# Rescheduling the last fed tile's shared-expert work, and the early weight splits, around the end of the attention pipeline

A Trainium2 kernel in raw Bass, reviewed for correctness before it was run.

## The reference

~~~python
import numpy as np
import jax
import jax.numpy as jnp
def _softmax(x, axis=-1):
    return jax.nn.softmax(x, axis=axis)
def _gelu(x):
    return jax.nn.gelu(x, approximate=True)
def _silu(x):
    return jax.nn.silu(x)
def _sigmoid(x):
    return jax.nn.sigmoid(x)
def _layernorm(x, axis=-1, eps=1e-05):
    m = jnp.mean(x, axis=axis, keepdims=True)
    v = jnp.var(x, axis=axis, keepdims=True)
    return (x - m) / jnp.sqrt(v + eps)
def _scatter_add(tgt, idx, src, axis=0):
    return tgt.at[idx].add(src)
def _segment_sum(src, seg, n):
    return jax.ops.segment_sum(src, seg, n)
kernel_name = 'mk_seq_preln_d1_jaxref_r4_7b0c52'
def setup_inputs(seed: int=0):
    np.random.seed(seed)
    _w = jnp.asarray
    def _L0_attn_setup():
        import jax, jax.numpy as jnp
        import numpy as np
        HID = 256
        NH = 4
        HD = HID // NH
        KS = 4
        C = 64
        EPS = 1e-05
        B = 4
        L = 1024
        def _causal_dwconv(x, w):
            xc = jnp.moveaxis(x, 1, 2)
            y = jax.lax.conv_general_dilated(xc, w, window_strides=(1,), padding=[(w.shape[-1] - 1, 0)], dimension_numbers=('NCH', 'OIH', 'NCH'), feature_group_count=w.shape[0])
            return jnp.moveaxis(jax.nn.silu(y), 1, 2)
        def _forward(x, Wq, Wk, Wv, Wb, conv_q, conv_k, conv_v, g, Wo):
            Bx, Lx, _ = x.shape
            N = Lx // C
            q = _causal_dwconv(x @ Wq, conv_q).reshape(Bx, Lx, NH, HD)
            k = _causal_dwconv(x @ Wk, conv_k).reshape(Bx, Lx, NH, HD)
            v = _causal_dwconv(x @ Wv, conv_v).reshape(Bx, Lx, NH, HD)
            q = q / jnp.linalg.norm(q, axis=-1, keepdims=True)
            k = k / jnp.linalg.norm(k, axis=-1, keepdims=True)
            beta = jax.nn.sigmoid(x @ Wb)
            Q = q.reshape(Bx, N, C, NH, HD)
            K = k.reshape(Bx, N, C, NH, HD)
            V = v.reshape(Bx, N, C, NH, HD)
            bta = beta.reshape(Bx, N, C, NH, 1)
            Kb = K * bta
            Vb = V * bta
            A = jnp.einsum('bnihd,bnjhd->bnij', Kb, K)
            T0 = jnp.eye(C, dtype=x.dtype) - jnp.tril(A, -1)
            col = jnp.arange(C)
            def body(i, T):
                row = jax.lax.dynamic_slice_in_dim(T, i, 1, axis=2)[:, :, 0]
                acc = jnp.einsum('bnj,bnjc->bnc', row, T)
                new_row = jnp.where(col < i, row + acc, row)
                return jax.lax.dynamic_update_slice_in_dim(T, new_row[:, :, None, :], i, axis=2)
            T = jax.lax.fori_loop(1, C, body, T0)
            W = jnp.einsum('bnij,bnjhd->bnihd', T, Kb)
            U = jnp.einsum('bnij,bnjhd->bnihd', T, Vb)
            def chunk_step(S, inp):
                q_i, k_i, w_i, u0 = inp
                Sd = jnp.diagonal(S, axis1=-2, axis2=-1)
                u_i = u0 - w_i * Sd[:, None]
                o_inter = q_i * Sd[:, None]
                A_i = jnp.tril(jnp.einsum('bchd,bchd->bc', q_i, k_i))
                o_intra = A_i[:, :, None, None] * u_i
                S = S + jnp.einsum('bchd,bche->bhde', k_i, u_i)
                return (S, o_inter + o_intra)
            xs = tuple((jnp.moveaxis(a, 1, 0) for a in (Q, K, W, U)))
            S0 = jnp.zeros((Bx, NH, HD, HD), x.dtype)
            S, O = jax.lax.scan(chunk_step, S0, xs)
            o = jnp.moveaxis(O, 0, 1).reshape(Bx, Lx, NH, HD)
            o = o * jax.lax.rsqrt(jnp.mean(o * o, axis=-1, keepdims=True) + EPS) * g
            out = o.reshape(Bx, Lx, NH * HD) @ Wo
            return (out, S)
        def _reference_tuple_inner(x, Wq, Wk, Wv, Wb, conv_q, conv_k, conv_v, g, Wo):
            return _forward(x, Wq, Wk, Wv, Wb, conv_q, conv_k, conv_v, g, Wo)
        key = jax.random.key(seed)
        ks = jax.random.split(key, 9)
        return {'x': jax.random.normal(ks[0], (B, L, HID), jnp.float32), 'Wq': jax.random.normal(ks[1], (HID, HID), jnp.float32) * 0.02, 'Wk': jax.random.normal(ks[2], (HID, HID), jnp.float32) * 0.02, 'Wv': jax.random.normal(ks[3], (HID, HID), jnp.float32) * 0.02, 'Wb': jax.random.normal(ks[4], (HID, NH), jnp.float32) * 0.02, 'conv_q': jax.random.normal(ks[5], (HID, 1, KS), jnp.float32) * 0.5, 'conv_k': jax.random.normal(ks[6], (HID, 1, KS), jnp.float32) * 0.5, 'conv_v': jax.random.normal(ks[7], (HID, 1, KS), jnp.float32) * 0.5, 'g': jnp.ones((HD,), jnp.float32), 'Wo': jax.random.normal(ks[8], (HID, HID), jnp.float32) * 0.02}
    _L0_attn_in = _L0_attn_setup()
    def _L0_ffn_setup():
        import jax, jax.numpy as jnp
        import numpy as np
        D = 256
        F = 4 * D
        E = 8
        NS = 2
        TOP_K = 2
        B, S = (2, 256)
        key = jax.random.key(seed)
        ks = jax.random.split(key, 7)
        w = 1.0 / np.sqrt(D)
        wf = 1.0 / np.sqrt(F)
        return {'x': jax.random.normal(ks[0], (B, S, D), jnp.float32), 'centroids': jax.random.normal(ks[1], (E, D), jnp.float32) * w, 'routing_bias': jnp.zeros((E,), jnp.float32), 'Wfc_r': jax.random.normal(ks[2], (E, F, D), jnp.float32) * w, 'Wproj_r': jax.random.normal(ks[3], (E, D, F), jnp.float32) * wf, 'Wfc_sh': jax.random.normal(ks[4], (NS, F, D), jnp.float32) * w, 'Wproj_sh': jax.random.normal(ks[5], (NS, D, F), jnp.float32) * wf}
    _L0_ffn_in = _L0_ffn_setup()
    _d = {'L0_attn_x': _L0_attn_in['x'], 'L0_attn_Wq': _L0_attn_in['Wq'], 'L0_attn_Wk': _L0_attn_in['Wk'], 'L0_attn_Wv': _L0_attn_in['Wv'], 'L0_attn_Wb': _L0_attn_in['Wb'], 'L0_attn_conv_q': _L0_attn_in['conv_q'], 'L0_attn_conv_k': _L0_attn_in['conv_k'], 'L0_attn_conv_v': _L0_attn_in['conv_v'], 'L0_attn_g': _L0_attn_in['g'], 'L0_attn_Wo': _L0_attn_in['Wo'], 'L0_ffn_centroids': _L0_ffn_in['centroids'], 'L0_ffn_routing_bias': _L0_ffn_in['routing_bias'], 'L0_ffn_Wfc_r': _L0_ffn_in['Wfc_r'], 'L0_ffn_Wproj_r': _L0_ffn_in['Wproj_r'], 'L0_ffn_Wfc_sh': _L0_ffn_in['Wfc_sh'], 'L0_ffn_Wproj_sh': _L0_ffn_in['Wproj_sh']}
    _x0 = _d['L0_attn_x']
    _d['L0_attn_x'] = jax.random.normal(jax.random.fold_in(jax.random.key(seed), 1), (2, 2048, 256), dtype=_x0.dtype)
    del _x0
    return _d
def reference(L0_attn_x, L0_attn_Wq, L0_attn_Wk, L0_attn_Wv, L0_attn_Wb, L0_attn_conv_q, L0_attn_conv_k, L0_attn_conv_v, L0_attn_g, L0_attn_Wo, L0_ffn_centroids, L0_ffn_routing_bias, L0_ffn_Wfc_r, L0_ffn_Wproj_r, L0_ffn_Wfc_sh, L0_ffn_Wproj_sh):
    def _L0_attn_ref(x, Wq, Wk, Wv, Wb, conv_q, conv_k, conv_v, g, Wo):
        import jax, jax.numpy as jnp
        import numpy as np
        HID = 256
        NH = 4
        HD = HID // NH
        KS = 4
        C = 64
        EPS = 1e-05
        B = 4
        L = 1024
        def _causal_dwconv(x, w):
            xc = jnp.moveaxis(x, 1, 2)
            y = jax.lax.conv_general_dilated(xc, w, window_strides=(1,), padding=[(w.shape[-1] - 1, 0)], dimension_numbers=('NCH', 'OIH', 'NCH'), feature_group_count=w.shape[0])
            return jnp.moveaxis(jax.nn.silu(y), 1, 2)
        def _forward(x, Wq, Wk, Wv, Wb, conv_q, conv_k, conv_v, g, Wo):
            Bx, Lx, _ = x.shape
            N = Lx // C
            q = _causal_dwconv(x @ Wq, conv_q).reshape(Bx, Lx, NH, HD)
            k = _causal_dwconv(x @ Wk, conv_k).reshape(Bx, Lx, NH, HD)
            v = _causal_dwconv(x @ Wv, conv_v).reshape(Bx, Lx, NH, HD)
            q = q / jnp.linalg.norm(q, axis=-1, keepdims=True)
            k = k / jnp.linalg.norm(k, axis=-1, keepdims=True)
            beta = jax.nn.sigmoid(x @ Wb)
            Q = q.reshape(Bx, N, C, NH, HD)
            K = k.reshape(Bx, N, C, NH, HD)
            V = v.reshape(Bx, N, C, NH, HD)
            bta = beta.reshape(Bx, N, C, NH, 1)
            Kb = K * bta
            Vb = V * bta
            A = jnp.einsum('bnihd,bnjhd->bnij', Kb, K)
            T0 = jnp.eye(C, dtype=x.dtype) - jnp.tril(A, -1)
            col = jnp.arange(C)
            def body(i, T):
                row = jax.lax.dynamic_slice_in_dim(T, i, 1, axis=2)[:, :, 0]
                acc = jnp.einsum('bnj,bnjc->bnc', row, T)
                new_row = jnp.where(col < i, row + acc, row)
                return jax.lax.dynamic_update_slice_in_dim(T, new_row[:, :, None, :], i, axis=2)
            T = jax.lax.fori_loop(1, C, body, T0)
            W = jnp.einsum('bnij,bnjhd->bnihd', T, Kb)
            U = jnp.einsum('bnij,bnjhd->bnihd', T, Vb)
            def chunk_step(S, inp):
                q_i, k_i, w_i, u0 = inp
                Sd = jnp.diagonal(S, axis1=-2, axis2=-1)
                u_i = u0 - w_i * Sd[:, None]
                o_inter = q_i * Sd[:, None]
                A_i = jnp.tril(jnp.einsum('bchd,bchd->bc', q_i, k_i))
                o_intra = A_i[:, :, None, None] * u_i
                S = S + jnp.einsum('bchd,bche->bhde', k_i, u_i)
                return (S, o_inter + o_intra)
            xs = tuple((jnp.moveaxis(a, 1, 0) for a in (Q, K, W, U)))
            S0 = jnp.zeros((Bx, NH, HD, HD), x.dtype)
            S, O = jax.lax.scan(chunk_step, S0, xs)
            o = jnp.moveaxis(O, 0, 1).reshape(Bx, Lx, NH, HD)
            o = o * jax.lax.rsqrt(jnp.mean(o * o, axis=-1, keepdims=True) + EPS) * g
            out = o.reshape(Bx, Lx, NH * HD) @ Wo
            return (out, S)
        def _reference_tuple_inner(x, Wq, Wk, Wv, Wb, conv_q, conv_k, conv_v, g, Wo):
            return _forward(x, Wq, Wk, Wv, Wb, conv_q, conv_k, conv_v, g, Wo)
        return _reference_tuple_inner(x, Wq, Wk, Wv, Wb, conv_q, conv_k, conv_v, g, Wo)[0]
    def _L0_ffn_ref(x, centroids, routing_bias, Wfc_r, Wproj_r, Wfc_sh, Wproj_sh):
        import jax, jax.numpy as jnp
        import numpy as np
        D = 256
        F = 4 * D
        E = 8
        NS = 2
        TOP_K = 2
        B, S = (2, 256)
        raw = jnp.einsum('bsd,ed->bse', x, centroids)
        routing_scores = jax.nn.sigmoid(raw)
        balanced = jax.nn.sigmoid(raw + routing_bias)
        _, top_idx = jax.lax.top_k(balanced, TOP_K)
        gathered = jnp.take_along_axis(routing_scores, top_idx, axis=-1)
        top_w = jax.nn.softmax(gathered, axis=-1)
        combine = jnp.sum(jax.nn.one_hot(top_idx, E, dtype=x.dtype) * top_w[..., None], axis=-2)
        h_sh = jax.nn.gelu(jnp.einsum('bsd,nfd->bsnf', x, Wfc_sh), approximate=False)
        shared_out = jnp.einsum('bsnf,ndf->bsd', h_sh, Wproj_sh)
        h_r = jax.nn.gelu(jnp.einsum('bsd,efd->bsef', x, Wfc_r), approximate=False)
        expert_out = jnp.einsum('bsef,edf->bsed', h_r, Wproj_r)
        routed_out = jnp.einsum('bsed,bse->bsd', expert_out, combine)
        return x + shared_out + routed_out
    x = L0_attn_x
    x = x + _L0_attn_ref(_layernorm(x, axis=-1), L0_attn_Wq, L0_attn_Wk, L0_attn_Wv, L0_attn_Wb, L0_attn_conv_q, L0_attn_conv_k, L0_attn_conv_v, L0_attn_g, L0_attn_Wo)
    x = x + _L0_ffn_ref(_layernorm(x, axis=-1), L0_ffn_centroids, L0_ffn_routing_bias, L0_ffn_Wfc_r, L0_ffn_Wproj_r, L0_ffn_Wfc_sh, L0_ffn_Wproj_sh)
    return x
_drawn_inputs = setup_inputs
def setup_inputs(seed=0):
    import zlib
    import numpy as np
    out = dict(_drawn_inputs(seed))
    spreads = {'L0_attn_g': (1.0, 0.2), 'L0_ffn_routing_bias': (0.0, 0.1)}
    factors = {}
    for name, (base, spread) in spreads.items():
        noise = np.random.default_rng([zlib.crc32(name.encode()), seed]).standard_normal(out[name].shape)
        drawn = base * np.exp(spread * noise) if base else spread * noise
        out[name] = jnp.asarray(drawn.astype(out[name].dtype))
    for name, factor in factors.items():
        out[name] = (out[name] * factor).astype(out[name].dtype)
    return out
~~~

## The kernel before

This version passed the check below.

Parts that the change does not touch are left out, as marked.

~~~python
from contextlib import ExitStack
import numpy as np
import concourse.bass as bass
from concourse import mybir
ALU = mybir.AluOpType
ACT = mybir.ActivationFunctionType
F32 = mybir.dt.float32
F16 = mybir.dt.float16
I32 = mybir.dt.int32
AX_X = mybir.AxisListType.X
P = 128
BATCH, SEQ, D = 2, 2048, 256
TOK = BATCH * SEQ
NH, HD = 4, 64
CH = 64
TAPS = 4
EPS = 1e-5
DB = D // P
GRP = 512
GT = GRP // P
GROUPS = TOK // GRP
ROUNDS = GROUPS // BATCH
GCH = GRP // CH
LEVELS = 6
FF = 1024
FB = FF // P
N_SH, N_RT, TOPK = 2, 8, 2
SLOTS = N_SH + N_RT
PIECE = 1024
PIECES = 2 * DB * FF // PIECE
SH_PIECES = N_SH * PIECES
RT_PIECES = N_RT * PIECES
CONSTS_MADE = 2 + 2 * BATCH
CONSTS_IN = 16 * 10
ROUTE_IN = 9
PROJ = 4 * DB
PROJ_ORDER = (2, 3, 6, 7, 4, 5, 0, 1)
CONV_ORDER = (2, 3, 4, 5, 0, 1)
XT = 256
SLOTS_A = 16
XB = XT // P
X_TILES = TOK // XT
TTOK = TOK // P
FULL_TILES = TOK * TOPK // XT
PAIR_TILES = N_RT * P // XT
R_TILES = FULL_TILES + PAIR_TILES
IDX_COLS = R_TILES * XB
X_SCALE = 256.0
W_SCALE = 256.0
H_SCALE = 64.0
def row_tile(n, h):
    return (SEQ // XT) * (n % BATCH) + (GRP // XT) * (n // BATCH) + h
FED = 7
FED_ROWS = [row_tile(n, 0) for n in range(FED)]
REST_ROWS = [row_tile(n, 1) for n in range(FED)] + [row_tile(n, h) for n in range(FED, GROUPS) for h in range(GRP // XT)]
EARLY = 5
FINAL = len(REST_ROWS) - EARLY
G_EARLY, G_ROUTED = FED, FED + EARLY
G_FINAL = G_ROUTED + R_TILES
U_EARLY, U_ROUTED = N_SH * FED, N_SH * (FED + EARLY)
U_FINAL = U_ROUTED + R_TILES
PEELED = 8
L_TILES = R_TILES + N_SH * FINAL
TABLE_STEPS = (2, 4)
LANE_TILES = 8
LANES_HOT = TTOK // LANE_TILES
EP = 16
ROUTER_AT = (0, GROUPS + 3)
ROUTER_STEPS = {0: (2,), 1: (3,), 2: (5,), 3: (4,), 4: (6,)}
CONST_ROOM = RT_PIECES * PIECE - 2 * GRP
EARLY_AT = {(slot, t): (SLOTS_A // 2) * (t - GROUPS - 1) + slot // 2
            for t in (GROUPS + 1, GROUPS + 2) for slot in range(1, SLOTS_A, 2)}
LOADS = [1, 1, 1, 2, 1, 2, 2, 2, 2, 2]
TABLE_PIECE = RT_PIECES - 8
TABLE_ROOM = TABLE_PIECE * PIECE
assert EP + sum(LOADS) == RT_PIECES and len(LOADS) == N_SH * EARLY
def pieces_of(k):
    return range(EP + sum(LOADS[:k]), EP + sum(LOADS[:k + 1]))
class Ring:
    def __init__(self, banks, fills, sem_full, sem_empty):
        self.banks, self.fills = banks, fills
        self.at = {name: i for i, (name, _) in enumerate(fills)}
        self.sem_full, self.sem_empty = sem_full, sem_empty
        self.count = {e: sum(o == e for _, o in fills) for e in sem_empty}
        self.rank = [sum(o == e for _, o in fills[:i]) for i, (_, e) in enumerate(fills)]
    def bank(self, name):
        return self.banks[self.at[name] % len(self.banks)]
    def full(self, n, name):
        return self.sem_full, n * len(self.fills) + self.at[name] + 1
    def empty(self, n, name):
# ... lines 91 to 100 left out
FRONT_FILLS = (
    [(f"proj{m}", "act") for m in PROJ_ORDER[:6]]
    + [("ssq", "act"), (f"proj{PROJ_ORDER[6]}", "act")]
    + [(f"tokK{h}", "dve") for h in range(2)]
    + [(f"proj{PROJ_ORDER[7]}", "act")]
    + [(f"KT{d}", "act") for d in range(DB)]
    + [("AT", "dve"), ("edges", "act"), ("X", "act")]
)
BACK_FILLS = (
    [("Y1", "act"), ("Z1", "dve")]
    + [(f"{w}{s - (w == 'XT')}", "dve" if w == "Z" else "act") for s in range(2, LEVELS) for w in ("Y", "XT", "Z")]
)
TAIL_FILLS = (
    [(f"ZK{d}", "dve") for d in range(DB)]
    + [("corr", "dve"), ("oss", "dve")]
    + [(f"rms{d}", "dve") for d in range(DB)]
    + [(f"attn{h}", "dve") for h in range(2)]
    + [(f"x2nT{d}", "act") for d in range(DB)]
    + [("logits", "dve")]
)
AHEAD_FILLS = [(f"xnT{d}", "dve") for d in range(DB)]
DOWN_SLOTS = {1: (0, 0), 3: (0, 1), 5: (1, 0), 6: (1, 1)}
UP_SLOT = SLOTS_A - 4 * N_SH
class Tile:
    def __init__(self, g, rows=None, k=None, half=None):
        self.g, self.rows, self.k, self.half = g, rows, k, half
    @property
    def routed(self):
        return self.rows is None
    @property
    def i(self):
        return self.g - G_ROUTED
    @property
    def par(self):
        return self.k if self.half is not None else self.g % 2
    @property
    def turn(self):
        return self.g - G_EARLY
    @property
    def stores(self):
        return self.g // 2 if self.g < G_ROUTED else (G_ROUTED + self.g - G_FINAL) // 2
    @property
    def scatters(self):
        return self.half - G_ROUTED // 2 if self.half is not None else self.i // 2
    def unit(self, e=0):
        if self.routed:
# ... lines 147 to 155 left out
    def loaded(self):
        return self.shared() - sum(g % 2 == self.par for g in range(FED))
def fed_tile(n):
    return Tile(n, FED_ROWS[n])
def early_tile(v):
# ... lines 161 to 166 left out
def final_tile(v):
    return Tile(G_FINAL + v, REST_ROWS[EARLY + v])
def late_units(eng, turn, up, down, between=None, spare=None, looped=L_TILES):
    units = [(early_tile(v), e) for v in range(EARLY) for e in range(N_SH)]
    units += [(routed_tile(i), 0) for i in range(L_TILES)]
    base = N_SH * EARLY
    def step(k):
        if k + 1 < len(units):
            up(*units[k + 1])
        if k + 2 < len(units) and units[k + 2][1] == 0:
            turn(units[k + 2][0])
        down(*units[k])
        if spare and k + 1 < len(LOADS):
# ... lines 180 to 196 left out
ACC_ROWS = FED_ROWS + REST_ROWS[:EARLY]
assert G_ROUTED % 2 == 0 and R_TILES % 2 == 0
SUM_UNITS = range(2, N_SH * FINAL + 1)
PER_SUM = G_ROUTED // (len(SUM_UNITS) - 1)
# ... lines 201 to 205 left out
SUMS = [s for u in SUM_UNITS for s in sums_at(u)]
# ... lines 207 to 209 left out
SCATTER_LAG = 4
# ... lines 211 to 220 left out
SPLIT_AT = [(8, 1), (9, 1), (13, 1), (14, 1), (8, 2), (9, 2), (13, 2), (14, 2)]
def build(nc, x, w_proj, conv_w, g_col, w_o, cent, bias, w_ffn,
          ident, lvl_masks, eye2, head_sel, head_ones, block_tri, row_iota, tile_iota, pref, lane_iota, col_iota, tok_base, part_iota, out):
    ctx = ExitStack()
    with ctx:
        def sb(name, shape, dt=F32):
            return ctx.enter_context(nc.sbuf_tensor(name, shape, dt))
        def sem(name):
            return ctx.enter_context(nc.semaphore(name))
        base_d = nc.dram_tensor("base_d", (TOK, D), F32).ap()
        x2n_d = nc.dram_tensor("x2n_d", (TOK, D), F32).ap()
        acc_d = nc.dram_tensor("acc_d", (TOK, D), F32).ap()
        yt_d = nc.dram_tensor("yt_d", (TOK * TOPK + IDX_COLS * P, D), F32).ap()
        W = sb("W", [P, SLOTS * PIECES, 2, PIECE], F16)
# ... lines 235 to 320 left out
        CT = early(LEVELS - 1, GT, P)
        Y, room = carve(arena, CONST_ROOM, (GT, P))
        AT = Y
# ... lines 324 to 340 left out
        ZB = early(DB, GRP)
# ... lines 342 to 344 left out
        PR = early(2, DB, GCH)
# ... lines 346 to 370 left out
        ps = ctx.enter_context(nc.psum_tensor("ps", [P, 8, 512], F32))
# ... lines 372 to 432 left out
        h_high = sem("h_high")
        h_low = sem("h_low")
        down_done = sem("down_done")
        y_out = sem("y_out")
# ... lines 437 to 453 left out
        dst_ready = sem("dst_ready")
        x_gathered = [sem(f"x_gathered{b}") for b in range(2)]
        gath_copied = sem("gath_copied")
        acc_in = [sem(f"acc_in{b}") for b in range(len(ACC_ROWS))]
        y_in = [sem(f"y_in{b}") for b in range(len(SUMS))]
        combined = sem("combined")
        acc_out = sem("acc_out")
        kept = sem("kept")
        passed = sem("passed")
        fr = Ring([ps[:, b, :] for b in (0, 1)], FRONT_FILLS, sem("front_full"),
                  {"act": sem("front_act"), "dve": sem("front_dve")})
        bk = Ring([ps[:, b, :] for b in (2, 3)], BACK_FILLS, sem("back_full"),
                  {"act": sem("back_act"), "dve": sem("back_dve")})
        tl = Ring([ps[:, b, :] for b in (4, 7)], TAIL_FILLS, sem("tail_full"),
                  {"act": sem("tail_act"), "dve": sem("tail_dve")})
        ah = Ring([ps[:, 7, :]], AHEAD_FILLS, sem("ahead_full"), {"dve": sem("ahead_dve")})
        rank_bank = ps[:, 7, :]
        turn_bank = ps[:, 4, :]
        assert XB == 2 and SLOTS_A - UP_SLOT == 4 * N_SH
        def up_bank(n, c):
            return ps[:, 5 + c % 2, :] if isinstance(n, int) and n < U_EARLY else ps[:, c, :]
        def down_bank(b):
            return ps[:, 5 + b, :]
        def tokens(ap, n):
            return ap[(n % BATCH) * SEQ + (n // BATCH) * GRP:(n % BATCH) * SEQ + (n // BATCH + 1) * GRP, :].rearrange(
                "(k p) d -> p k d", p=P)
        def rows_of(ap, t):
            return ap[bass.ds(t * XT, XT), :].rearrange("(k p) d -> p k d", p=P)
        def piece(n, half):
            return W[:, n:n + 1, half, :]
        def weight(slot, k, half, cols):
            if isinstance(slot, int):
                return W[:, slot * PIECES + k, half, cols]
            return W[:, bass.ds(slot + k, 1), half, cols].rearrange("p a n -> p (a n)")
        def x_there(t):
            if t.routed:
                return x_gathered[t.par], 16 * XB * (t.half - G_ROUTED // 2 - (G_ROUTED % 2) * (1 - t.par) + 1 if t.half is not None
                                                    else t.i // 2 + 1)
            return x_loaded[t.par], 16 * t.loaded()
# ... lines 493 to 501 left out
        def _(sp):
# ... lines 503 to 522 left out
            def load_base(t):
                if t.g >= 2:
                    before = t.g - 2 if t.g < G_FINAL + 2 else None
                    if t.g < G_ROUTED:
                        sp.wait_ge(y_out, N_SH * before + 1)
                    elif before is not None:
                        sp.wait_ge(y_out, U_ROUTED)
                    else:
                        sp.wait_ge(y_out, t.unit() - N_SH * 2 + 1)
                sp.dma_start(bt[t.par], rows_of(base_d, t.rows)).then_inc(base_in[t.par], 16)
            def load_tile(t):
                if t.turn >= 2:
                    sp.wait_ge(x_turned, t.turn - 1)
                sp.dma_start(xg[t.par], rows_of(x2n_d, t.rows)).then_inc(x_loaded[t.par], 16)
            def store_acc(t):
# ... lines 538 to 546 left out
            PIECES_AT = {(6, 0): range(0, 4), (6, 1): range(4, 7), (6, 2): range(7, 8), (6, 3): range(8, 9),
                         (7, 0): range(9, 12), (7, 1): range(12, 15), (7, 2): range(15, 16)}
            for n in range(GROUPS):
# ... lines 550 to 553 left out
                if n == GROUPS - 1:
                    sp.wait_ge(xn_ready, GT * GROUPS)
                    load_tile(early_tile(0))
                    load_tile(early_tile(1))
                    sp.wait_ge(*bk.full(GROUPS - 1, f"Z{LEVELS - 1}"))
                    for dst, src in ((scr["rc"], block_tri), (scr["prefc"], pref), (scr["biasc"], bias),
                                     (scr["kc"], row_iota), (scr["tc"], tile_iota), (scr["lanec"], lane_iota),
# ... lines 561 to 631 left out
        def _(pool):
# ... lines 633 to 639 left out
            def front(slot, n, b):
# ... lines 641 to 643 left out
                if slot == 9:
                    pool.wait_ge(at_kept, n + 1)
                    if n:
                        pool.wait_ge(*bk.full(n - 1, f"Y{LEVELS - 1}"))
                    for s in range(1, LEVELS):
                        pool.tensor_tensor(CT[:, s - 1], AT, masks[:, s].unsqueeze(1).to_broadcast([P, GT, P]),
# ... lines 650 to 682 left out
            def gather_static(i):
                t = routed_tile(i)
                pool.wait_ge(x_turned, t.turn - 1)
                for c in range(XB):
                    gather(t, c, idx[:, XB * i + c:XB * i + c + 1])
# ... lines 688 to 696 left out
            def tile_looped(k, j):
                t, done = looped_tile(k, j), looped_tile(k, j - SCATTER_LAG)
                pool.wait_ge(x_turned, t.turn - 1)
                pool.tensor_copy(gath[:, j, :], idx[:, bass.ds(t.i * XB, XB)]).then_inc(gath_copied, 1)
                settled(pool, gath_copied, t.i * 2 - 2 * PEELED + 1)
# ... lines 702 to 727 left out
            def load_final(q):
                t = routed_tile(R_TILES + q)
                pool.wait_ge(x_turned, t.turn - 1)
                for c in range(XB):
                    rows = REST_ROWS[EARLY + q // N_SH] * XT + c * P
# ... lines 733 to 738 left out
        def _(act):
            act.wait_ge(consts_made, CONSTS_MADE)
            act.wait_ge(const_in, CONSTS_IN)
            for a in range(DB):
                act.activation(wp[:, 0, a], wp_stage[:, a], ACT.Copy, scale=W_SCALE).then_inc(wp_high, 1)
            def put(ring, n, name, dst):
                act.wait_ge(*ring.full(n, name))
                act.copy(dst, ring.bank(name)).then_inc(ring.empty(n, name)[0], 1)
            def front(slot, n, b):
                def silu(m):
# ... lines 749 to 806 left out
                if slot == 9:
                    act.wait_ge(*fr.full(n, "AT"))
                    if n:
                        act.wait_ge(*bk.full(n - 1, f"Z{LEVELS - 1}"))
                    act.copy(AT.rearrange("p k t -> p (k t)"), fr.bank("AT")).then_inc(at_kept, 1)
                if slot == 10:
                    act.wait_ge(*fr.full(n, "edges"))
# ... lines 814 to 817 left out
            def back(slot, n, b):
                if slot < 10 and slot % 2 == 0:
                    s = slot // 2 + 1
                    put(bk, n, f"Y{s}", Y.rearrange("p k t -> p (k t)"))
                    if s > 1:
                        put(bk, n, f"XT{s - 1}", XTr.rearrange("p k t -> p (k t)"))
            def tail(slot, n, b):
                if slot == 1:
# ... lines 826 to 844 left out
                if slot == 13:
                    for d in range(DB):
                        put(tl, n, f"x2nT{d}", x2nT[:, d])
                if slot == 14 and n < FED:
                    act.wait_ge(*tl.empty(n, f"x2nT{DB - 1}"))
                    if n >= 2:
                        act.wait_ge(up_done, 4 * N_SH * (n - 1))
                    act.activation(xs[n % 2][:, 0], x2nT[:, :, 0:XT], ACT.Copy, scale=X_SCALE).then_inc(fed_high, 1)
            def ahead(slot, n, b):
                if slot == 8:
                    act.wait_ge(nmr_ready, n + 1)
                    if n:
                        act.wait_ge(*fr.full(n - 1, "tokK1"))
                        act.wait_ge(*ah.full(n - 1, "xnT1"))
                    for k in range(GT):
                        act.activation(xn[:, k], xl[:, k], ACT.Identity, bias=nmr[:, k:k + 1],
                                       scale=rstd[:, k:k + 1]).then_inc(xn_ready, 1)
                if slot in (10, 11):
                    d = slot - 10
                    act.wait_ge(*ah.full(n, f"xnT{d}"))
                    act.activation(xnT[:, 0, d], ah.bank(f"xnT{d}"), ACT.Copy, scale=X_SCALE).then_inc(xnT_high, 1)
            def gelu(n, c):
                act.wait_ge(up_done, 4 * n + c + 1)
                act.activation(up_bank(n, c), up_bank(n, c), ACT.Gelu,
                               scale=1.0 / (X_SCALE * W_SCALE)).then_inc(gelu_done, 1)
            def high(n, b, c):
                act.wait_ge(gelu_done, 4 * n + c + 1)
                act.activation(hs[b][:, 0, 2 * c:2 * c + 2].rearrange("p f t -> p (f t)"), up_bank(n, c),
                               ACT.Copy, scale=H_SCALE).then_inc(h_high, 1)
            def up_piece(slot, n, b):
                if slot >= UP_SLOT:
                    e, c = divmod(slot - UP_SLOT, 4)
                    u = N_SH * n + e
                    gelu(u, c)
                    if c == 0 and u >= 2:
                        act.wait_ge(down_done, u - 1)
                    high(u, e, c)
            def split_piece(slot, t):
                for p in range(SH_PIECES):
                    if (slot, t) == SPLIT_AT[p]:
                        act.wait_ge(w_in[p % 2], 16 * (p // 2 + 1))
                        act.activation(piece(p, 0), wstage[:, p % 2:p % 2 + 1, :], ACT.Copy, scale=W_SCALE).then_inc(w_high, 1)
            def split_high(p):
                act.wait_ge(rw_in[p % 2], 16 * (p // 2 + 1))
                if p == 0:
                    act.wait_ge(*fr.full(GROUPS - 1, "X"))
                    act.wait_ge(edges_kept, 2 * GROUPS)
                if p == EP // 2:
                    act.wait_ge(*bk.full(GROUPS - 1, f"Z{LEVELS - 1}"))
                    act.wait_ge(tt_ready, GROUPS)
                    act.wait_ge(masked, (LEVELS - 1) * GROUPS)
                    act.wait_ge(v_products, GROUPS - 1)
                    act.wait_ge(o_ready, GROUPS - 1)
                if p == TABLE_PIECE:
                    act.wait_ge(picked, 1)
                act.activation(piece(SH_PIECES + p, 0), wstage[:, p % 2:p % 2 + 1, :], ACT.Copy,
                               scale=W_SCALE).then_inc(rw_high, 1)
            def extras(slot, t):
                split_piece(slot, t)
                if (slot, t) in EARLY_AT:
                    split_high(EARLY_AT[slot, t])
                if (slot, t) == ROUTER_AT:
                    act.wait_ge(kept, 1)
                    act.wait_ge(route_in, 16 * ROUTE_IN)
                    act.activation(scr["sc"], logits[:], ACT.Sigmoid).then_inc(scored, 1)
                    act.wait_ge(route, 1)
                    act.activation(scr["bl"], scr["z"], ACT.Sigmoid).then_inc(scored, 1)
            run_attention(front, back, tail, ahead, up=up_piece, extra=extras)
            def x_high_half(t):
                act.wait_ge(x_turned, t.turn + 1)
                act.wait_ge(up_done, 4 * (t.unit() - (1 if t.routed else N_SH)))
                act.activation(xs[t.par][:, 0].rearrange("p d t -> p (d t)"), turn_bank, ACT.Copy,
# ... lines 917 to 937 left out
        def _(pe):
            pe.wait_ge(consts_made, CONSTS_MADE)
            pe.wait_ge(const_in, CONSTS_IN)
            def fill(ring, n, name):
                if n or ring.at[name] >= len(ring.banks):
                    pe.wait_ge(*ring.free(n, name))
                return ring.bank(name)
            def by_tile(ring, n, name, product):
                to = fill(ring, n, name)
                for k in range(GT):
                    last = product(to[:, k * P:(k + 1) * P], k)
                last.then_inc(ring.sem_full, 1)
            def turn_back(ring, n, name, src, d):
                by_tile(ring, n, name, lambda to, k: pe.transpose(to, src[:, k, d * P:(d + 1) * P], idt[:]))
            def turn_out(ring, n, name, src, h):
                to = fill(ring, n, name)
                for k in range(2):
                    for d in range(DB):
                        last = pe.transpose(to[:, k * D + d * P:k * D + (d + 1) * P],
                                            src[:, d, (2 * h + k) * P:(2 * h + k + 1) * P], idt[:])
                last.then_inc(ring.sem_full, 1)
            def head_sums(dst, src):
                for k in range(GT):
# ... lines 961 to 1015 left out
            def back(slot, n, b):
                if slot < 10:
                    s = slot // 2 + 1
                    if slot % 2 == 0:
                        if s == 1:
                            pe.wait_ge(masked, (LEVELS - 1) * (n + 1))
                            pe.wait_ge(*fr.empty(n, "X"))
                        else:
                            pe.wait_ge(*bk.empty(n, f"Z{s - 1}"))
                        by_tile(bk, n, f"Y{s}", lambda to, k: pe.matmul(to, CT[:, s - 1, k], X[b][:, k], start=True, stop=True))
                        if s > 1:
                            by_tile(bk, n, f"XT{s - 1}", lambda to, k: pe.transpose(to, X[b][:, k], idt[:]))
                    else:
                        pe.wait_ge(*bk.empty(n, f"Y{s}"))
                        if s > 1:
                            pe.wait_ge(*bk.empty(n, f"XT{s - 1}"))
                        by_tile(bk, n, f"Z{s}", lambda to, k: pe.matmul(to, XTr[:, k], Y[:, k], start=True, stop=True))
            def tail(slot, n, b):
# ... lines 1034 to 1065 left out
                if slot == 12:
                    pe.wait_ge(x2n_ready, GT * (n + 1))
                    for d in range(DB):
                        if d == 1:
                            pe.wait_ge(*ah.empty(min(n + 3, GROUPS - 1), "xnT1"))
                        turn_back(tl, n, f"x2nT{d}", x2n, d)
                if slot == 14:
                    for d in range(DB):
                        pe.wait_ge(*tl.empty(n, f"x2nT{d}"))
                    to = fill(tl, n, "logits")
                    for k in range(GT):
                        for d in range(DB):
# ... lines 1078 to 1087 left out
            def up_part(n, c, slot, x_halves):
                for f in range(2):
                    cols = slice((2 * c + f) * P, (2 * c + f + 1) * P)
                    parts = [(d, hw, hx) for d in range(DB) for hw, hx in ((0, 0), (0, 1), (1, 0))]
                    for q, (d, hw, hx) in enumerate(parts):
                        last = pe.matmul(up_bank(n, c)[:, f * XT:(f + 1) * XT], weight(slot, d, hw, cols), x_halves[:, hx, d],
                                         start=(q == 0), stop=(q == len(parts) - 1))
                last.then_inc(up_done, 1)
            def up_pair(n, c, slots, x_halves):
                for f in range(2):
                    cols = slice((2 * c + f) * P, (2 * c + f + 1) * P)
                    parts = [(d, hw, hx) for d in range(DB) for hw, hx in ((0, 0), (0, 1), (1, 0))]
                    for k, slot in enumerate(slots):
                        for q, (d, hw, hx) in enumerate(parts):
                            last = pe.matmul(up_bank(n, c)[:, f * XT + k * P:f * XT + (k + 1) * P], weight(slot, d, hw, cols),
                                             x_halves[:, hx, d, k * P:(k + 1) * P], start=(q == 0), stop=(q == len(parts) - 1))
                last.then_inc(up_done, 1)
            def down_part(b, c, slot):
                parts = [(f, hh, hw) for f in range(FB) for hh, hw in ((0, 0), (0, 1), (1, 0))]
                for q, (f, hh, hw) in enumerate(parts):
                    cols = slice(f % 4 * D, (f % 4 + 1) * D)
                    last = pe.matmul(down_bank(b)[:, c * D:(c + 1) * D], hs[b][:, hh, f, c * P:(c + 1) * P],
                                     weight(slot, DB + f // 4, hw, cols), start=(q == 0), stop=(q == len(parts) - 1))
                return last
            def up_piece(slot, n, b):
                if slot >= UP_SLOT:
                    e, c = divmod(slot - UP_SLOT, 4)
                    u = N_SH * n + e
                    if slot == UP_SLOT:
                        if not n:
                            pe.wait_ge(w_split, SH_PIECES)
                        pe.wait_ge(fed_low, n + 1)
                    if e == 0 and c < 2 and n:
                        pe.wait_ge(y_out, N_SH * (n - 1) + c + 1)
                    elif 4 * u + c >= 2:
                        pe.wait_ge(h_low, 4 * u + c - 1)
                    up_part(u, c, e, xs[n % 2])
            def down_piece(slot, n, b):
                if slot in DOWN_SLOTS:
                    e, c = DOWN_SLOTS[slot]
                    if c == 0:
                        pe.wait_ge(h_low, 4 * N_SH * n + 4 + 3 + e)
                    last = down_part(e, c, e)
                    if c == XB - 1:
                        last.then_inc(down_done, 1)
            def rank_rows():
                pe.wait_ge(kept, 1)
                pe.wait_ge(mask_ready, 1)
                maskf = scr["mask"].rearrange("p t e -> p (t e)")
                pe.matmul(rank_bank[:, 0:TTOK * N_RT], scr["rc"][:, 0], maskf, start=True, stop=True)
                pe.matmul(rank_bank[:, TTOK * N_RT:2 * TTOK * N_RT], scr["rc"][:, 1], maskf,
                          start=True, stop=True).then_inc(ranked, 1)
            run_attention(front, back, tail, ahead, down=down_piece, up=up_piece, lead=True)
            def table(c):
                pe.wait_ge(lanes_hot, LANES_HOT * (c + 1))
                pe.wait_ge(cols_hot, c + 1)
                for q in range(TTOK):
                    last = pe.matmul(rank_bank[:, 0:2 * IDX_COLS].rearrange("p (a n) -> p a n", a=2), scr["laneh"][:, q], scr["colh"][:, :, q],
                                     start=(c == 0 and q == 0), stop=(c == TOPK - 1 and q == TTOK - 1))
                last.then_inc(table_done, 1)
            def turn(t):
                pe.wait_ge(*x_there(t))
                if not isinstance(t.g, int) or t.turn:
                    pe.wait_ge(x_low, t.turn)
                for d in range(DB):
                    for c in range(XB):
                        last = pe.transpose(turn_bank[:, d * XT + c * P:d * XT + (c + 1) * P],
                                            xg[t.par][:, c, d * P:(d + 1) * P], idt[:])
                last.then_inc(x_turned, 1)
            def slot_of(t, e):
                if t.routed:
                    return pe.value_load(eid[0:1, bass.ds(XB * t.i + e, 1)], min_val=0, max_val=(SLOTS - 1) * PIECES)
                return e
            pair_slots = {}
            def paired(t):
                return t.routed and isinstance(t.g, int) and t.i < PAIR_TILES
            def up(t, e):
                n = t.unit(e)
                if t.routed and isinstance(t.g, int) and t.i == 0:
                    pe.wait_ge(routed, 1 + N_SH)
                    pe.wait_ge(rw_low, RT_PIECES)
                slots = [slot_of(t, c) for c in range(XB)] if paired(t) else [slot_of(t, e)]
                if paired(t):
                    pair_slots[t.i] = slots
                pe.wait_ge(x_low, t.turn + 1)
                for c in range(4):
                    pe.wait_ge(h_low, 4 * n + (c - 3))
                    if paired(t):
                        up_pair(n, c, slots, xs[t.par])
                    else:
                        up_part(n, c, slots[0], xs[t.par])
            def down(t, e):
                n, b = t.unit(e), t.unit_par(e)
                slots = pair_slots[t.i] if paired(t) else [slot_of(t, e)] * XB
                pe.wait_ge(h_low, 4 * n + 4)
                pe.wait_ge(y_out, n - 1)
                for c in range(XB):
# ... lines 1185 to 1189 left out
            def between(k):
                if k in TABLE_STEPS:
                    table(TABLE_STEPS.index(k))
            late_units(pe, turn, up, down, between, spare)
        @block.vector
        def _(dve):
# ... lines 1196 to 1220 left out
            def front(slot, n, b):
# ... lines 1222 to 1258 left out
                if slot == 9:
                    dve.wait_ge(at_kept, n + 1)
                    dve.tensor_tensor(XTr, fr.bank("AT").rearrange("p (k t) -> p k t", k=GT),
                                      masks[:, 0].unsqueeze(1).to_broadcast([P, GT, P]), ALU.mult).then_inc(fr.empty(n, "AT")[0], 1)
                    dve.wait_ge(*fr.empty(n, "AT"))
                    dve.tensor_tensor(XTr, XTr, idt[:].unsqueeze(1).to_broadcast([P, GT, P]), ALU.add).then_inc(x0t_ready, 1)
                if slot == 14:
# ... lines 1266 to 1270 left out
            def back(slot, n, b):
                if slot < 10 and slot % 2:
                    s = slot // 2 + 1
                    dve.wait_ge(*bk.full(n, f"Z{s}"))
                    dve.tensor_tensor(flat(X[b]), flat(X[b]), bk.bank(f"Z{s}"), ALU.add).then_inc(bk.empty(n, f"Z{s}")[0], 1)
                    if s == LEVELS - 1:
                        dve.wait_ge(*bk.empty(n, f"Z{s}"))
                        dve.scalar_tensor_tensor(X[b], X[b], 3.0, minus2i.unsqueeze(1).to_broadcast([P, GT, P]),
                                                 ALU.mult, ALU.add).then_inc(tt_ready, 1)
            def tail(slot, n, b):
# ... lines 1281 to 1365 left out
                if slot == 14:
                    dve.wait_ge(*tl.full(n, "logits"))
                    at = b * (TTOK // BATCH) + GT * it
                    dve.tensor_copy(logits[:, at:at + GT, :],
                                    tl.bank("logits")[:, 0:GT * N_RT].rearrange("p (k e) -> p k e", e=N_RT)).then_inc(tl.empty(n, "logits")[0], 1)
                    if n < FED:
                        dve.wait_ge(fed_high, n + 1)
                        dve.scalar_tensor_tensor(xs[n % 2][:, 1], x2nT[:, :, 0:XT], X_SCALE, xs[n % 2][:, 0],
                                                 ALU.mult, ALU.subtract).then_inc(fed_low, 1)
            def ahead(slot, n, b):
# ... lines 1376 to 1386 left out
            def low(n, b, c):
                dve.wait_ge(h_high, 4 * n + c + 1)
                hi, lo = (hs[b][:, q, 2 * c:2 * c + 2].rearrange("p f t -> p (f t)") for q in range(2))
                dve.scalar_tensor_tensor(lo, up_bank(n, c), H_SCALE, hi, ALU.mult, ALU.subtract).then_inc(h_low, 1)
            def y_shared(t, e):
                n, b = t.unit(e), t.unit_par(e)
                dve.wait_ge(down_done, n + 1)
                if e == 0:
                    dve.wait_ge(base_in[t.par], 16 * t.shared())
                    if G_FINAL <= t.g < G_FINAL + 2:
                        dve.wait_ge(y_scattered[t.par], 16 * XB * (R_TILES // 2))
                    elif t.g >= 2:
                        dve.wait_ge(y_stored[t.par], 16 * t.stores)
                else:
                    dve.wait_ge(y_out, n)
                flat = lambda a: a.rearrange("p k d -> p (k d)")
                dve.scalar_tensor_tensor(flat(yo[t.par]), down_bank(b), 1.0 / (H_SCALE * W_SCALE),
                                         flat(bt[t.par] if e == 0 else yo[t.par]), ALU.mult, ALU.add).then_inc(y_out, 1)
            def up_piece(slot, n, b):
                if slot >= UP_SLOT:
                    e, c = divmod(slot - UP_SLOT, 4)
                    low(N_SH * n + e, e, c)
            def down_piece(slot, n, b):
                if slot in DOWN_SLOTS and DOWN_SLOTS[slot][1] == XB - 1:
                    y_shared(fed_tile(n), DOWN_SLOTS[slot][0])
            def split_piece(slot, t):
                for p in range(SH_PIECES):
                    if (slot, t) == SPLIT_AT[p]:
                        dve.wait_ge(w_high, p + 1)
                        dve.scalar_tensor_tensor(piece(p, 1), wstage[:, p % 2:p % 2 + 1, :], W_SCALE, piece(p, 0),
                                                 ALU.mult, ALU.subtract).then_inc(w_split, 1)
            r = scr
            step = [0]
            def then(ins, s=route):
                step[0] += 1
                ins.then_inc(route, 1)
                dve.wait_ge(route, step[0])
            def over_tiles(a):
                return a.unsqueeze(1).to_broadcast([P, TTOK, a.shape[-1]])
            def over_experts(a):
                return a.unsqueeze(2).to_broadcast([P, a.shape[-1], N_RT])
            def pick(hot):
                then(dve.tensor_reduce(r["m"], r["bl"], AX_X, ALU.max))
# ... lines 1430 to 1435 left out
            def router(part):
                if part == 0:
                    dve.wait_ge(*tl.empty(GROUPS - 1, "logits"))
                    dve.sem_inc(kept, 1)
                    dve.wait_ge(route_in, 16 * ROUTE_IN)
                    then(dve.tensor_tensor(r["z"], logits[:], over_tiles(r["biasc"]), ALU.add))
                    then(dve.memset(r["onec"], 1.0))
                    dve.wait_ge(scored, 2)
# ... lines 1444 to 1447 left out
                if part == 1:
# ... lines 1449 to 1454 left out
                    then(dve.tensor_reduce(r["nb"], r["cmp"], AX_X, ALU.add))
                    then(dve.tensor_scalar(r["used"], r["nb"], float(XT), None, ALU.mult))
                    then(dve.tensor_tensor(r["half"], r["inc"][:, TTOK - 1, :], r["used"], ALU.is_gt))
                    full, halves = r["ends"][:, 0:N_RT], r["ends"][:, N_RT:2 * N_RT]
# ... lines 1459 to 1463 left out
                    then(dve.tensor_tensor(r["start"], r["tb"], r["nb"], ALU.subtract))
                    then(dve.tensor_scalar(r["start"], r["start"], float(XT), None, ALU.mult))
                    then(dve.tensor_tensor(r["shift"], halves, r["half"], ALU.subtract))
                    then(dve.tensor_tensor(r["shift"], r["shift"], full, ALU.subtract))
# ... lines 1468 to 1537 left out
            def x_low_half(t):
                dve.wait_ge(x_high, t.turn + 1)
                hi, lo = (xs[t.par][:, q].rearrange("p d t -> p (d t)") for q in range(2))
                dve.scalar_tensor_tensor(lo, turn_bank, X_SCALE, hi, ALU.mult, ALU.subtract).then_inc(x_low, 1)
# ... lines 1542 to 1616 left out
def laid_out(i):
# ... lines 1618 to 1624 left out
    return {
# ... lines 1626 to 1628 left out
        "g_col": split(np.tile(i["L0_attn_g"], NH)[:, None])[:, :, 0],
# ... lines 1630 to 1634 left out
_ORDER = ["x", "w_proj", "conv_w", "g_col", "w_o", "cent", "bias", "w_ffn",
          "ident", "lvl_masks", "eye2", "head_sel", "head_ones", "block_tri", "row_iota", "tile_iota", "pref", "lane_iota", "col_iota", "tok_base", "part_iota"]
def kernel(**inputs):
# ... lines 1638 to 1641 left out
    args = [nc.dram_tensor(f"in_{n}", arrays[n].shape, mybir.dt.from_np(arrays[n].dtype), kind="ExternalInput").ap()
            for n in _ORDER]
    out = nc.dram_tensor("out", (TOK, D), F32, kind="ExternalOutput").ap()
# ... lines 1645 to 1649 left out
~~~

## The change

When the last attention group is in its tail, the front and back rings are finished and PSUM banks 0 to 3 sit idle. The change starts the last fed tile's up-projections at slots 2 and 3 of that round, in those four banks, instead of queueing them behind banks 5 and 6 at slots 8 to 15. To make room, the previous tile's first down-projection is issued whole in slot 1, and early weight pieces 8, 9, 10 and 12 move to later slots. Waits on the ring releases and on the logits release replace orderings that the old slots gave.

~~~diff
--- before.py
+++ after.py
@@ -68,9 +68,10 @@
 ROUTER_AT = (0, GROUPS + 3)
 ROUTER_STEPS = {0: (2,), 1: (3,), 2: (5,), 3: (4,), 4: (6,)}
 CONST_ROOM = RT_PIECES * PIECE - 2 * GRP
 EARLY_AT = {(slot, t): (SLOTS_A // 2) * (t - GROUPS - 1) + slot // 2
-            for t in (GROUPS + 1, GROUPS + 2) for slot in range(1, SLOTS_A, 2)}
+            for t in (GROUPS + 1,) for slot in range(1, SLOTS_A, 2)}
+EARLY_AT |= {(slot, GROUPS + 2): SLOTS_A // 2 + q for q, slot in enumerate((4, 5, 6, 7, 10, 11, 13, 15))}
 LOADS = [1, 1, 1, 2, 1, 2, 2, 2, 2, 2]
 TABLE_PIECE = RT_PIECES - 8
 TABLE_ROOM = TABLE_PIECE * PIECE
 assert EP + sum(LOADS) == RT_PIECES and len(LOADS) == N_SH * EARLY
@@ -118,10 +119,17 @@
     + [(f"x2nT{d}", "act") for d in range(DB)]
     + [("logits", "dve")]
 )
 AHEAD_FILLS = [(f"xnT{d}", "dve") for d in range(DB)]
-DOWN_SLOTS = {1: (0, 0), 3: (0, 1), 5: (1, 0), 6: (1, 1)}
-UP_SLOT = SLOTS_A - 4 * N_SH
+DOWN_SLOTS = {1: ((0, 0),), 3: ((0, 1),), 5: ((1, 0),), 6: ((1, 1),)}
+DOWN_SLOTS_TAIL = {1: ((0, 0), (0, 1)), 5: ((1, 0),), 6: ((1, 1),)}
+Y_SLOTS = {3: 0, 6: 1}
+UP_SLOTS = {SLOTS_A - 4 * N_SH + 4 * e + c: ((e, c),) for e in range(N_SH) for c in range(4)}
+UP_SLOTS_TAIL = {2: ((0, 0), (0, 1)), 3: ((0, 2), (0, 3)), 8: ((1, 0),), 9: ((1, 1),), 10: ((1, 2),), 11: ((1, 3),)}
+def downs(slot, n):
+    return (DOWN_SLOTS_TAIL if n == FED - 2 else DOWN_SLOTS).get(slot, ())
+def ups(slot, n):
+    return (UP_SLOTS_TAIL if n == FED - 1 else UP_SLOTS).get(slot, ())
 class Tile:
     def __init__(self, g, rows=None, k=None, half=None):
         self.g, self.rows, self.k, self.half = g, rows, k, half
     @property
@@ -468,11 +476,11 @@
                   {"act": sem("tail_act"), "dve": sem("tail_dve")})
         ah = Ring([ps[:, 7, :]], AHEAD_FILLS, sem("ahead_full"), {"dve": sem("ahead_dve")})
         rank_bank = ps[:, 7, :]
         turn_bank = ps[:, 4, :]
-        assert XB == 2 and SLOTS_A - UP_SLOT == 4 * N_SH
+        assert XB == 2
         def up_bank(n, c):
-            return ps[:, 5 + c % 2, :] if isinstance(n, int) and n < U_EARLY else ps[:, c, :]
+            return ps[:, 5 + c % 2, :] if isinstance(n, int) and n < U_EARLY - N_SH else ps[:, c, :]
         def down_bank(b):
             return ps[:, 5 + b, :]
         def tokens(ap, n):
             return ap[(n % BATCH) * SEQ + (n // BATCH) * GRP:(n % BATCH) * SEQ + (n // BATCH + 1) * GRP, :].rearrange(
@@ -871,10 +879,9 @@
                 act.wait_ge(gelu_done, 4 * n + c + 1)
                 act.activation(hs[b][:, 0, 2 * c:2 * c + 2].rearrange("p f t -> p (f t)"), up_bank(n, c),
                                ACT.Copy, scale=H_SCALE).then_inc(h_high, 1)
             def up_piece(slot, n, b):
-                if slot >= UP_SLOT:
-                    e, c = divmod(slot - UP_SLOT, 4)
+                for e, c in ups(slot, n):
                     u = N_SH * n + e
                     gelu(u, c)
                     if c == 0 and u >= 2:
                         act.wait_ge(down_done, u - 1)
@@ -1109,23 +1116,28 @@
                     last = pe.matmul(down_bank(b)[:, c * D:(c + 1) * D], hs[b][:, hh, f, c * P:(c + 1) * P],
                                      weight(slot, DB + f // 4, hw, cols), start=(q == 0), stop=(q == len(parts) - 1))
                 return last
             def up_piece(slot, n, b):
-                if slot >= UP_SLOT:
-                    e, c = divmod(slot - UP_SLOT, 4)
+                for e, c in ups(slot, n):
                     u = N_SH * n + e
-                    if slot == UP_SLOT:
+                    if (e, c) == (0, 0):
                         if not n:
                             pe.wait_ge(w_split, SH_PIECES)
                         pe.wait_ge(fed_low, n + 1)
-                    if e == 0 and c < 2 and n:
+                    if n == FED - 1:
+                        if e == 0:
+                            ring, kept_act, kept_dve = (fr, "X", "AT") if c < 2 else (bk, f"XT{LEVELS - 2}", f"Z{LEVELS - 1}")
+                            pe.wait_ge(*ring.empty(GROUPS - 1, kept_act))
+                            pe.wait_ge(*ring.empty(GROUPS - 1, kept_dve))
+                        else:
+                            pe.wait_ge(h_low, 4 * (u - 1) + c + 1)
+                    elif e == 0 and c < 2 and n:
                         pe.wait_ge(y_out, N_SH * (n - 1) + c + 1)
                     elif 4 * u + c >= 2:
                         pe.wait_ge(h_low, 4 * u + c - 1)
                     up_part(u, c, e, xs[n % 2])
             def down_piece(slot, n, b):
-                if slot in DOWN_SLOTS:
-                    e, c = DOWN_SLOTS[slot]
+                for e, c in downs(slot, n):
                     if c == 0:
                         pe.wait_ge(h_low, 4 * N_SH * n + 4 + 3 + e)
                     last = down_part(e, c, e)
                     if c == XB - 1:
@@ -1146,8 +1158,10 @@
                                      start=(c == 0 and q == 0), stop=(c == TOPK - 1 and q == TTOK - 1))
                 last.then_inc(table_done, 1)
             def turn(t):
                 pe.wait_ge(*x_there(t))
+                if isinstance(t.g, int) and not t.turn:
+                    pe.wait_ge(*tl.empty(GROUPS - 1, "logits"))
                 if not isinstance(t.g, int) or t.turn:
                     pe.wait_ge(x_low, t.turn)
                 for d in range(DB):
                     for c in range(XB):
@@ -1402,14 +1416,13 @@
                 flat = lambda a: a.rearrange("p k d -> p (k d)")
                 dve.scalar_tensor_tensor(flat(yo[t.par]), down_bank(b), 1.0 / (H_SCALE * W_SCALE),
                                          flat(bt[t.par] if e == 0 else yo[t.par]), ALU.mult, ALU.add).then_inc(y_out, 1)
             def up_piece(slot, n, b):
-                if slot >= UP_SLOT:
-                    e, c = divmod(slot - UP_SLOT, 4)
+                for e, c in ups(slot, n):
                     low(N_SH * n + e, e, c)
             def down_piece(slot, n, b):
-                if slot in DOWN_SLOTS and DOWN_SLOTS[slot][1] == XB - 1:
-                    y_shared(fed_tile(n), DOWN_SLOTS[slot][0])
+                if slot in Y_SLOTS:
+                    y_shared(fed_tile(n), Y_SLOTS[slot])
             def split_piece(slot, t):
                 for p in range(SH_PIECES):
                     if (slot, t) == SPLIT_AT[p]:
                         dve.wait_ge(w_high, p + 1)
~~~

## The check

The check is the build for the chip, then a run in the instruction-level simulator with its race detector on. The run must end, and the outputs must be finite and agree with the reference within bounds. The ways it can end:

A. it passes
B. a data race: two accesses to the same memory (SBUF, PSUM or DRAM) that nothing orders, a PSUM bank conflict among them
C. a semaphore race: a wait that different increments can meet, or an increment or clear that is not ordered with a wait and can change what the wait sees
D. deadlock or hang: instructions wait on each other for ever, whether the build finds the cycle, the simulator stops, or the run times out
E. NaN or inf turns up in an output or on the way
F. wrong values: finite, but they differ from the reference by more than the check allows
G. a read of memory that was never written or still holds another tile's data, or an access out of bounds
H. the build refuses the kernel: no space, an operand or instruction that the hardware rules do not allow, or a check of the builder such as low-precision accumulation
I. the chip stops the program with an error

## The review, before the run

The round numbers are inferred from the waits, since `run_attention` is not shown. `ahead(n)` runs at t=n, front at n+1, back at n+2, tail at n+3, up at n+4 and down at n+5. At t=10 this gives tail(7), up(6) with units 12 and 13, and down(5) with units 10 and 11.

**Banks 0–3, new owner.** `n < U_EARLY - N_SH` is n < 12, so units 12 and 13 use `ps[:, c, :]`.
- Front ring: the last fills are AT (bank 1, dve), edges (bank 0, act) and X (bank 1, act). Waiting for X and AT of group 7 demands the full release counts of both engines.
- Back ring: XT4 is index 12 (bank 2, act) and Z5 is index 13 (bank 3, dve). Both are last of their owner, so both banks are covered.
- All these releases belong to t≤9, so PE cannot block itself.
- Unit 13 waits `h_low >= 4*(u-1)+c+1`, the last reader of bank c.
- Unit 14 waits `4*n + (c-3)`, which is 53 at c=0 and releases exactly unit 13's bank 0.

**Banks 5 and 6, least trusted.** The removed `y_out` wait ordered the y reads of units 10 and 11 before PE reused these banks. Down(12) now waits only for h_low 55, and down(13) only for 56.
- Bank 5: `y_shared` of unit 11 waits `y_out >= 11` on DVE before any low of unit 13, so the order is explicit.
- Bank 6: y of unit 11 is at slot 6 and low(13,3) at slot 11, both on DVE. The order rests on DVE completing in issue order.
- The old version appears to use the same rule. Logits are copied at slot 14, low(13,3) ran at slot 15, and `turn` then overwrote bank 4 with h_low 56 as the only visible link. That version passed.

**Bank 4.** Low(13,3) now precedes the logits copy, so that link is gone. The added `pe.wait_ge(*tl.empty(GROUPS - 1, "logits"))` restores it for the first turn. Bank 7 is guarded by `kept`.

**hs and xs.**
- High(12,0) waits `down_done >= 11`. Down(10) now finishes in slot 1, and act needs it in slot 2.
- High(13,0) waits for 12, given at slot 6 and needed at slot 8. The low halves follow through `h_high`.
- `fed_low >= 7` comes from tail(6) slot 14, one round earlier.
- Late tiles overwrite xs[1] after up_done 48 and xs[0] after 56; both are still right.

**Counts.** Units 12 and 13 are still issued c=0..3 in order on PE, ACT and DVE, so `up_done`, `gelu_done`, `h_high` and `h_low` keep their meaning. `Y_SLOTS` keeps slots 3 and 6. The tail dictionary issues down_done for unit 10 at slot 1, before `y_shared` at slot 3.

**Early pieces.** Pieces 8..15 move from slots 1,3,5,7,9,11,13,15 to 4,5,6,7,10,11,13,15. No piece is earlier, so the waits on tt_ready, masked, v_products and o_ready are no harder. The two staging buffers leave piece 11 at slot 7 needing DVE's piece 9 at slot 5, where it used to be slot 3. That is tighter but still points backwards. The unseen SP order could deadlock, for example, if tail(7) needed, at about slots 4–5 or 9–10, a transfer queued behind those loads. Nothing shown suggests one.

**Orderings lost because unit 13 ends at slot 11.** Act's `up_done` 56 no longer implies that PE's logits matmul is over. Act waits `kept` at (0, 11) before any later piece overwrites the arena. DVE's router waits for the logits release itself.

**Build and numerics.** `UP_SLOT` is removed from every visible use. A leftover in hidden lines would stop the build, but the pieces test their own slots. Products, scales and accumulation order are unchanged, and nothing new is read unwritten.

Chances: A 79%, B 8%, C 1%, D 7%, E 1%, F 1%, G 1%, H 2%, I 0%.

Forecast: A

## The result

The version passed the check. It also gave the right result on a Trainium2 chip.

## An earlier try

An earlier version of this change failed with a data race:

~~~text
PsumBankConflict: PSUM bank conflict (core 0): PE WRITE(ps) and the earlier DVE READ(ps) both use PSUM bank 4, partitions 0-31, and nothing orders them: the earlier instruction is DVE instruction #715 and engine PE is only synchronized with DVE instructions through #712. Two engines may not access one 2048-byte PSUM bank within the same 32-partition quadrant at the same time, reads included and whether or not their bytes overlap (here partitions 0-127 on DVE and 0-127 on PE): the bank is one single-ported RAM per partition and the hardware does not arbitrate. On trn2 the NEFF runs to completion and NRT reports TRAINIUM_NC_ERROR_TYPE_PSUM_COLLISION (NRT_EXEC_COMPLETED_WITH_ERR, code 1004), a colliding read can return corrupted data and a colliding Activation or DVE write is mostly dropped; measured for every pairing of a PE write, an Activation read or write and a DVE read or write in one block, clean across quadrants and across banks. Order the two with a semaphore wait, or put them on different banks. (neuron-cc's scheduler fences such pairs, in a pass concourse does not run; Tile serializes the accesses to each PSUM bank.)
[cut]
~~~

From that version to this one:

~~~diff
--- before.py
+++ after.py
@@ -1153,18 +1153,20 @@
             def table(c):
                 pe.wait_ge(lanes_hot, LANES_HOT * (c + 1))
                 pe.wait_ge(cols_hot, c + 1)
                 for q in range(TTOK):
                     last = pe.matmul(rank_bank[:, 0:2 * IDX_COLS].rearrange("p (a n) -> p a n", a=2), scr["laneh"][:, q], scr["colh"][:, :, q],
                                      start=(c == 0 and q == 0), stop=(c == TOPK - 1 and q == TTOK - 1))
                 last.then_inc(table_done, 1)
             def turn(t):
                 pe.wait_ge(*x_there(t))
+                if isinstance(t.g, int) and not t.turn:
+                    pe.wait_ge(*tl.empty(GROUPS - 1, "logits"))
                 if not isinstance(t.g, int) or t.turn:
                     pe.wait_ge(x_low, t.turn)
                 for d in range(DB):
                     for c in range(XB):
                         last = pe.transpose(turn_bank[:, d * XT + c * P:d * XT + (c + 1) * P],
                                             xg[t.par][:, c, d * P:(d + 1) * P], idt[:])
                 last.then_inc(x_turned, 1)
             def slot_of(t, e):
                 if t.routed:
~~~

## Which parts matter

Each of these was run through the same check:

- the change without its part at lines 72 to 72 (from `for t in (GROUPS + 1, GROUPS + 2) for slot in range(1, SLOTS_A, 2)}`) of the kernel before: passed the check

## Why

The last fed tile, n = FED − 1 = 6, owns shared units 12 and 13. The change moves their up-projections out of banks 5 and 6 and earlier in their round. Each ordering that the old place gave had to be replaced or shown to be unnecessary.

**Bank 4, settled by the earlier try.** In the old layout the last chunk of unit 13 sat at slot 15. DVE copied the logits at slot 14, so its `low` for that chunk came afterwards. PE's down-projection of unit 13 waits `h_low` ≥ 8·6 + 4 + 3 + 1 = 56, which therefore covered the copy.

`UP_SLOTS_TAIL` puts that chunk at slot 11, so 56 no longer says anything about slot 14. The earlier try failed on bank 4: PE was synchronized through DVE #712, and the unordered read was #715. The only difference from that try to this version is `pe.wait_ge(*tl.empty(GROUPS - 1, "logits"))` in `turn`, with the `if` that limits it to the first turn. That #715 is the logits copy, and that the write is the first `turn`, is read from this fix. Later turns wait on `x_low`, which DVE raises after reading the bank.

**Banks 0 to 3.** `n < U_EARLY - N_SH` is n < 12, so units 12 and 13 use `ps[:, c, :]`. For group 7, "X" and "AT" are the last front-ring releases of ACT and DVE. "XT4" and "Z5" are the last of the back ring. Waiting for both owners covers every earlier reader of those banks. Unit 13 then waits `4 * (u - 1) + c + 1`, the `low` of unit 12 that read the same bank. Unit 14 waits 56 − 3 = 53 for bank 0, which is unit 13's first `low`.

**The removed `y_out` wait.** Keeping it would have deadlocked (not run). On PE, chunk (0, 0) of unit 12 stands at slot 2 and would wait `y_out` ≥ 11. DVE posts that in `y_shared` at slot 3, behind its own `low` of unit 12 at slot 2. So PE would wait for DVE's slot 3, while DVE at slot 2 waits, through ACT, for PE's blocked matmul.

The wait is no longer needed at that place, because unit 12's up-projection does not touch banks 5 and 6. The down-projections that next write those banks wait for `h_low` 55 and 56. DVE reaches those counts after both `y_shared` calls of tile 5, at slots 3 and 6. The tool's wording, "synchronized with DVE instructions through #712", counts an engine's instructions in order, which fits this chain.

**Buffers.** ACT's first `high` of unit 12 waits `down_done` ≥ 11 at slot 2. `DOWN_SLOTS_TAIL` gives it from PE's slot 1. DVE still reads the result at slot 3 through `Y_SLOTS`.

**Early weight pieces.** With the `EARLY_AT` change left out the version still passed. Correctness does not depend on moving pieces 8 to 15; what the move gains in time is not shown.

The evidence does not say which of the new ring waits for banks 0 to 3 is strictly needed, since none of those was removed in a run.

## On a chip

The chip run gave the right result, so little stays open beyond what one run samples. The Trainium skill's "PSUM — Partial Sum Buffer" says the hardware does not arbitrate two engines on one bank and quadrant, so a collision from a missing order there shows only if the accesses overlap in time. The simulator's ordering check is therefore the stronger evidence for banks 0 to 6.

## The review in hindsight

The forecast was right. The deciding step was the bank 4 paragraph: "Low(13,3) now precedes the logits copy, so that link is gone." The review found that the old version had no explicit wait there. It saw which slot move broke the implied one, and named the added `tl.empty` wait as the repair. The earlier try failed on bank 4 and was fixed by that guarded wait.

The review gave the least trust to banks 5 and 6; it found an explicit order for bank 5, and for bank 6 an order that rests on DVE completing in issue order. That place held, and its comparison with the old use of `h_low` 56 was sound. The one recorded failure came from bank 4 instead.

Its reading that the moved early pieces meet no harder waits agrees with the pass of this version; the run without that part shows that the old slots pass as well.

## What to carry to other kernels

When work moves to an earlier slot, list what its old position implied for other engines. A count that once came after an unrelated read may now come before it, as `h_low` 56 did for the logits copy in bank 4. Give such a read its own wait at the next writer of the bank. The Trainium skill's "PSUM — Partial Sum Buffer" asks for this order per bank and quadrant, reads included.
